# A change to a kernel

A Trainium2 kernel in raw Bass. Each change is traced through the code before it is run; then its result is given, and at the end why.

## The inputs

From the reference program:

~~~python
kernel_name = 'mk_gnn_resnorm_d4_gnn_r8_561e7b'
~~~

The reference program's inputs, by name, type and shape:

~~~text
x: float32 [12500, 16]
src: int32 [412500]
dst: int32 [412500]
edge_attr_16: float32 [412500, 16]
edge_type_8: int32 [412500]
L0_gnn_edge_emb: float32 [8, 256]
L0_gnn_w_ih: float32 [48, 16]
L0_gnn_w_hh: float32 [48, 16]
L0_gnn_b_ih: float32 [48]
L0_gnn_b_hh: float32 [48]
L1_gnn_We: float32 [16, 256]
L1_gnn_be: float32 [256]
L1_gnn_bias: float32 [16]
L2_gnn_W1: float32 [8, 16, 16]
L2_gnn_root1: float32 [16, 16]
L2_gnn_b1: float32 [16]
L2_gnn_W2: float32 [8, 16, 16]
L2_gnn_root2: float32 [16, 16]
L2_gnn_b2: float32 [16]
L3_gnn_W1: float32 [64, 32]
L3_gnn_b1: float32 [64]
L3_gnn_W2: float32 [16, 64]
L3_gnn_b2: float32 [16]
~~~

## The kernel

This version passes the check below. Parts that the changes do not touch are left out, as marked.

~~~python
from contextlib import ExitStack, contextmanager
import concourse.bass as bass
import concourse.mybir as mybir
import numpy as np
F32, I32, BF16 = mybir.dt.float32, mybir.dt.int32, mybir.dt.bfloat16
F16, F8 = mybir.dt.float16, mybir.dt.float8e4
ALU = mybir.AluOpType
ACT = mybir.ActivationFunctionType
AX = mybir.AxisListType
P = 128
N_NODES = 12500
N_EDGES = 412500
D = 16
TYPES = 8
BLOCKS = -(-N_NODES // P)
NODE_PAD = BLOCKS * P
JUNK = NODE_PAD - 1
LAST_NODES = N_NODES - (BLOCKS - 1) * P
REAL_TILES = -(-N_EDGES // P)
LOAD_GROUPS = -(-REAL_TILES // P)
TILES = LOAD_GROUPS * P
LAST_FULL = N_EDGES // P - (LOAD_GROUPS - 1) * P
LAST_EDGES = N_EDGES % P
# ... lines 24 to 31 stand in the diff
SELF = GROUPS
NT = GROUPS + 1
BATCH = 10
BATCHES = NT // BATCH
SPREAD = 3
HOTS = GROUPS * SPREAD + 1
SLOTS = QUADS * P * NT
TRASH = SLOTS + TILES * P
RW = D + 5
ST_SEL = HOTS * P
ST_KIND = ST_SEL + NT * P
ST_CODE = ST_KIND + NT * 8
ST_SELT = ST_CODE + NT * 4
ST_BYTES = ST_SELT + NT * P
NOWHERE = 1000000.0
SHARE = 11
# ... lines 48 to 51 left out
AW = D + 1
# ... lines 53 to 56 left out
BOUNDED = "a block's range ends with the last tile, and a step or two of pads follow"
# ... lines 58 to 60 left out
    sb = lambda name, shape, dt=F32: ctx.enter_context(nc.sbuf_tensor(name, shape, dt))
# ... lines 62 to 70 left out
    m.upper_b = sb("upper_b", [P, P], BF16)
    m.ones_b = sb("ones_b", [P, P], BF16)
# ... lines 73 to 77 left out
    m.node = sb("node", [P, BLOCKS])
    m.code_of = sb("code_of", [P, SPREAD])
# ... lines 80 to 83 left out
    m.last = sb("last", [1, BLOCKS], I32)
# ... lines 85 to 104 left out
    sb = lambda name, shape, dt=F32: ctx.enter_context(nc.sbuf_tensor(name, shape, dt))
# ... lines 106 to 111 left out
def stage_semaphores(nc, prefix):
    with ExitStack() as ctx:
        used = []
        def sem(name):
            used.append(ctx.enter_context(nc.semaphore(f"{prefix}_{name}")))
# ... lines 117 to 123 left out
def load_and_constants(nc, m, e, a, tables, rec, spills):
    with ExitStack() as ctx:
        sb = lambda name, shape, dt=F32: ctx.enter_context(nc.sbuf_tensor(name, shape, dt))
        pb = lambda name, shape: ctx.enter_context(nc.psum_tensor(name, shape, F32))
        sem = ctx.enter_context(stage_semaphores(nc, "load"))
        raw = [sb(f"raw{n}", [P, LOAD_GROUPS, P], I32) for n in range(3)]
        row = [sb(f"row{n}", [P, P]) for n in range(3)]
        wih = sb("wih", [D, 3 * D])
        emb = sb("emb", [D, TYPES * D])
        ia, ib, ic = (r[:, :, :].rearrange("p j t -> p (j t)") for r in raw)
        wide_zero = sb("wide_zero", [P, NT * RW])
        tmin = sb("tmin", [P, LOAD_GROUPS])
        tmax = sb("tmax", [P, LOAD_GROUPS])
        tnum = sb("tnum", [P, LOAD_GROUPS])
        tback = sb("tback", [P, LOAD_GROUPS])
# ... lines 139 to 144 stand in the diff
        odd = sb("odd", [1, 2], I32)
        need = sb("need", [1, QUADS, Q])
        start_tile = sb("start_tile", [1, QUADS, Q])
        limit = sb("limit", [1, QUADS])
        sofar = [sb(f"sofar{n}", [1, QUADS + 1]) for n in range(2)]
        ps_w = pb("ps_w", [P, 3 * D])
        ps_t = [pb(f"ps_t{n}", [P, P]) for n in range(3)]
# ... lines 152 to 158 left out
        rows_ready, cols_in_psum, cols_taken, w0_in_psum, ends_ready, ends_in_psum, span_ready, span_in_psum = (
            sem(n) for n in ("rows_ready", "cols_in_psum", "cols_taken", "w0_in_psum", "ends_ready", "ends_in_psum",
# ... lines 161 to 163 left out
        with nc.Block() as block:
            @block.sync
            def _(sp):
                ids = (a["src"], a["dst"], a["edge_type_8"])
                full = (LOAD_GROUPS - 1) * P * P
                for n in range(3):
                    sp.dma_start(raw[n][:, 0:LOAD_GROUPS - 1, :],
                                 ids[n][0:full].rearrange("(j t e) -> t j e", t=P, e=P)).then_inc(ids_in, 16)
# ... lines 172 to 197 left out
            def small_loads():
# ... lines 199 to 227 left out
                for p in range(3):
                    for side in range(2):
                        at = (3 * side + p) * (D + 1)
                        for n in range(2):
                            part = (n + side) % 2
                            yield m.w3s[at:at + D, n * HID:(n + 1) * HID], a["w3_1_t"][part * D:(part + 1) * D, :]
            n_w[0] = len(list(small_loads()))
            @block.scalar
            def _(act):
                act.wait_ge(zeros_made, 5)
                for out, in_ in small_loads():
# ... lines 239 to 247 stand in the diff
            @block.gpsimd
            def _(pool):
# ... lines 250 to 294 left out
            def _(dve):
                v = nc.vector
                count = [0]
                def link(ins):
                    count[0] += 1
                    ins.then_inc(dve_step, 1)
                    dve.wait_ge(dve_step, count[0])
# ... lines 302 to 346 left out
                link(v.tensor_scalar(span_i[:, 2:3], span[:, 3:4], float(C - 1), float(C), ALU.add, ALU.max))
                link(v.tensor_scalar(span_i[:, 2:3], span_i[:, 2:3], C.bit_length() - 1, None, ALU.arith_shift_right))
# ... lines 349 to 351 left out
                dve.wait_ge(span_in_psum, 1)
                v.tensor_copy(start_tile[:, :, :].rearrange("a n q -> a (n q)")[:, 0:BLOCKS], ps_s[0:1, 1, 0:BLOCKS])
# ... lines 354 to 360 stand in the diff
                    d, old, new = 1 << n, sofar[n & 1], sofar[1 - (n & 1)]
                    v.tensor_copy(new[:, 0:d], old[:, 0:d])
                    link(v.tensor_tensor(new[:, d:QUADS + 1], old[:, d:QUADS + 1], old[:, 0:QUADS + 1 - d], ALU.add))
                link(v.tensor_copy(m.quad_steps[0:1, 0:QUADS + 1], sofar[1][:, :]))
                link(v.tensor_scalar(odd[:, 1:2], m.quad_steps[0:1, QUADS:QUADS + 1], RING, None, ALU.add))
                v.tensor_scalar(m.quad_steps[0:1, QUADS + 1:QUADS + 2], odd[:, 1:2], -RING, None, ALU.bitwise_and)
# ... lines 367 to 369 left out
                link(v.tensor_scalar(odd[:, 0:1], total, 1, None, ALU.bitwise_and))
                link(v.tensor_tensor(total, total, odd[:, 0:1], ALU.add))
                v.tensor_scalar(m.last[0:1, :], m.steps[0:1, 1:BLOCKS + 1], 1.0, None, ALU.subtract)
# ... lines 373 to 403 stand in the diff
                v.memset(m.ones_b[:, :], 1.0)
def sort_pass(nc, m, e, attr, rec, stream, tail):
    with ExitStack() as ctx:
        sb = lambda n, shape, dt=F32: ctx.enter_context(nc.sbuf_tensor(f"sort_{n}", shape, dt))
        pb = lambda n, shape: ctx.enter_context(nc.psum_tensor(f"sort_{n}", shape, F32))
        sem = ctx.enter_context(stage_semaphores(nc, "sort"))
        ring = sb("ring", [P, RING, Q, C, RW])
# ... lines 411 to 452 stand in the diff
            return i0, i1
        def first_tiles(eng, n):
            return [eng.value_load(m.quad_tile0[0:1, bass.ds(n, 1), q:q + 1].squeeze(1), min_val=0, max_val=REAL_TILES - 1)
                    for q in range(Q)]
        def all_steps(eng):
            i0 = eng.value_load(m.quad_steps[0:1, QUADS:QUADS + 1], min_val=1, max_val=1 << 20)
            i1 = eng.value_load(m.quad_steps[0:1, QUADS + 1:QUADS + 2], min_val=RING, max_val=1 << 20)
            return i0, i1
        def tiles(at, n):
            return bass.ds(nc.s_assert_within(at, 0, TILES - n, skip_runtime_bounds_check_because=BOUNDED), n)
        def local(i, i0):
            return nc.s_assert_within(i - i0, 0, TILES // C, skip_runtime_bounds_check_because=BOUNDED) & LOCAL
        def place_of(i):
            return bass.ds(i & (RING - 1), 1)
        def hots(h):
            return made[:, h, :].bitcast(F8)
        with nc.Block() as block:
            @block.sync
            def _(sp):
                rows = attr.rearrange("(t p) f -> p t f", p=P)
                def load_attrs(n):
                    i0, i1 = quad_range(sp, n)
                    t0 = first_tiles(sp, n)
# ... lines 476 to 485 stand in the diff
                    sp.sem_inc(sp_passed, 1)
                    sp.wait_ge(built, b + 1)
                    sp.sem_inc(sp_passed, 1)
# ... lines 489 to 491 left out
                def store(b, h):
                    sp.wait_ge(built, b + 1 + 2)
                    sp.sem_inc(sp_passed, 1)
                    sp.wait_ge(stored, b * 32 + 64)
                    sp.sem_inc(sp_passed, 1)
                    sp.dma_start(stream[bass.ds(b, 1), :, :].squeeze(0), made[:, h, 0:ST_CODE // 2]).then_inc(stored, 16)
                    sp.dma_start(tail[bass.ds(b, 1), :, :].squeeze(0), made[:, h, ST_CODE // 2:]).then_inc(stored, 16)
                def move_blocks(n, blocks):
                    _, i1 = quad_range(sp, n)
                    sp.wait_ge(scattered, i1 + RING)
                    sp.sem_inc(sp_passed, 1)
                    load_records(n * Q, n, 0)
                    load_records(n * Q + 1, n, 1)
                    for q in range(blocks):
                        store(n * Q + q, q & 1)
# ... lines 507 to 516 stand in the diff
                    n = sp.value_load(m.spill[0:1, Q + 1 + q:Q + 2 + q], min_val=0, max_val=TILES * P)
                    at = nc.s_assert_within(n + SLOTS, 0, TRASH, skip_runtime_bounds_check_because=BOUNDED)
                    sp.dma_start(rec[q][bass.ds(at, P), :], zero_rec[:, :]).then_inc(wiped, 16)
                sp.wait_ge(wiped, 16 * Q)
                sp.wait_ge(stored, (BLOCKS + 2) * 32)
            @block.gpsimd
            def _(pool):
# ... lines 524 to 530 stand in the diff
                        for c in range(C):
                            for q in range(Q):
                                pool.wait_ge(landed[q], u * (16 * C) + (s * C + c) * 16)
                                pool.sem_inc(passed, 1)
                                nc.gpsimd.indirect_dma_start(
                                    out=rec[q], out_offset=bass.IndirectOffsetOnAxis(ap=idx[:, s, q, c:c + 1], axis=0),
                                    in_=ring[:, s, q, c, :], in_offset=None).then_inc(landed[q], 16)
                            if c == 0:
                                pool.sem_inc(scattered, 1)
                for q in range(Q):
                    pool.wait_ge(landed[q], end * (16 * C))
                pool.sem_inc(scattered, 1)
# ... lines 543 to 577 stand in the diff
                def count(a):
# ... lines 579 to 598 stand in the diff
                    count(i0 + n)
                    with pe.Fori(i0, i1) as i:
                        count(i + n + 1)
                        count_late(i)
                def turn(b, h):
                    pe.wait_ge(codes_made, b + 1)
                    for n in range(NT // 2):
                        pe.wait_ge(rows_taken, b * (NT // 2) + n + 1)
# ... lines 607 to 610 left out
                        last.then_inc(rows_ready, 1)
                one_quad(0)
                with pe.Fori(0, QUADS - 1) as n:
                    one_quad(n + 1)
                    for q in range(Q):
                        turn(n * Q + q, q & 1)
                for b in range((QUADS - 1) * Q, BLOCKS):
                    turn(b, b & 1)
# ... lines 619 to 624 stand in the diff
                v.tensor_copy(none[:, :], m.trash_row[:, :].to_broadcast([P, Q * C])).then_inc(ring_made, 1)
                v.tensor_scalar(row_first[:, :], m.first[:, 0:QUADS], float(NT), None, ALU.mult).then_inc(ring_made, 1)
                for q in range(Q):
                    v.tensor_scalar(key_bias[:, :, q], m.minus_first[:, 0:QUADS], 3.0 * NT, -float(q * P * NT), ALU.mult, ALU.add)\
                        .then_inc(ring_made, 1)
                dve.wait_ge(ring_made, 5 + Q)
# ... lines 631 to 646 stand in the diff
                    my_keys = keys[:, place_of(i), :, :].squeeze(1)
                    done = [0]
                    def made_one(ins):
                        done[0] += 1
                        ins.then_inc(step, 1)
                        return done[0]
# ... lines 653 to 666 stand in the diff
                    n_rank = made_one(v.tensor_reduce(rank[:, :, :], before[:, :, :, :], AX.X, ALU.add))
                    need(n_inside)
                    n_here = made_one(v.scalar_tensor_tensor(here[:, :, :], off[:, :, :], float(NT), inside[:, :, :],
                                                             ALU.is_lt, ALU.mult))
                    need(n_rank)
                    v.tensor_scalar(late[:, :, :], rank[:, :, :], float(P), None, ALU.is_ge).then_inc(late_made, 1)
                    n_slot = made_one(v.scalar_tensor_tensor(slot[:, :, :], rank[:, :, :], float(NT), my_keys, ALU.mult, ALU.add))
# ... lines 674 to 686 left out
                    dve.wait_ge(scattered, i + 1)
# ... lines 688 to 690 left out
                def one_quad(n):
                    i0, i1 = quad_range(dve, n)
# ... lines 693 to 696 left out
                    dve.wait_ge(base_made, n + 1)
# ... lines 698 to 701 left out
                    dve.sem_inc(taken, 1)
                def build(b, h):
                    now = hots(h)
# ... lines 705 to 708 left out
                    v.tensor_scalar(dst_lo[:, h, :], recb[:, h, :, D + 2:D + 3].squeeze(2), m.minus_first[:, bass.ds(b, 1)],
                                    None, ALU.add).then_inc(step_b, 1)
                    dve.wait_ge(stored, b * 32 + 32)
                    dve.sem_inc(dve_passed, 1)
                    v.tensor_copy(made[:, h, ST_CODE // 2:ST_SELT // 2].bitcast(F32), recb[:, h, :, D + 1:D + 2].squeeze(2))
                    v.tensor_tensor(now[:, ST_KIND:ST_CODE].rearrange("p (j t) -> p j t", t=TYPES),
                                    m.iota[:, 1:1 + TYPES].unsqueeze(1).to_broadcast([P, NT, TYPES]),
                                    recb[:, h, :, D + 3:D + 4].to_broadcast([P, NT, TYPES]), ALU.is_equal, saturate=False)
                    dve.wait_ge(step_b, b + 1)
                    dve.sem_inc(dve_passed, 1)
                    for q in range(BATCHES):
                        js = slice(q * BATCH, (q + 1) * BATCH)
                        v.tensor_tensor(now[:, ST_SEL + q * BATCH * P:ST_SEL + (q + 1) * BATCH * P]
                                        .rearrange("p (j n) -> p j n", n=P),
# ... lines 723 to 746 stand in the diff
                    one_quad(n + 1)
                    for q in range(Q):
                        build(n * Q + q, q & 1)
                i0, i1 = all_steps(dve)
                with dve.Fori(i0, i1) as i:
                    dve.wait_ge(scattered, i + 1)
                    v.tensor_copy(idx[:, place_of(i), :, :].squeeze(1).rearrange("p q c -> p (q c)"), none[:, :])\
# ... lines 754 to 756 left out
                v.tensor_scalar(spill_f[:, :], late_base[0:1, :], float(P - 1 - SLOTS), float(P), ALU.add, ALU.max)\
                    .then_inc(base_made, 1)
                v.tensor_scalar(m.spill[:, Q + 1:2 * Q + 1], late_base[0:1, :], float(SLOTS), None, ALU.subtract)\
                    .then_inc(spill_made, 1)
                dve.wait_ge(base_made, QUADS + 1)
                v.tensor_copy(spill_i[:, :], spill_f[:, :]).then_inc(base_made, 1)
                dve.wait_ge(base_made, QUADS + 2)
                v.tensor_scalar(spill_i[:, :], spill_i[:, :], 7, None, ALU.logical_shift_right).then_inc(base_made, 1)
                dve.wait_ge(base_made, QUADS + 3)
                v.tensor_copy(spill_sum[0][:, :], spill_i[:, :]).then_inc(base_made, 1)
                dve.wait_ge(base_made, QUADS + 4)
                v.tensor_copy(spill_sum[1][:, 0:1], spill_sum[0][:, 0:1])
                v.tensor_tensor(spill_sum[1][:, 1:Q], spill_sum[0][:, 1:Q], spill_sum[0][:, 0:Q - 1], ALU.add).then_inc(base_made, 1)
                dve.wait_ge(base_made, QUADS + 5)
                v.tensor_copy(spill_sum[0][:, 0:2], spill_sum[1][:, 0:2])
                v.tensor_tensor(spill_sum[0][:, 2:Q], spill_sum[1][:, 2:Q], spill_sum[1][:, 0:Q - 2], ALU.add).then_inc(base_made, 1)
                dve.wait_ge(base_made, QUADS + 6)
                v.tensor_copy(m.spill[:, 1:Q + 1], spill_sum[0][:, :])
def spill_pass(nc, m, name, rec, table, sums, wide, by_attr):
    cols = wide * D + (0 if by_attr else TYPES)
    with ExitStack() as ctx:
        sb = lambda n, shape, dt=F32: ctx.enter_context(nc.sbuf_tensor(f"{name}_{n}", shape, dt))
        pb = lambda n, shape: ctx.enter_context(nc.psum_tensor(f"{name}_{n}", shape, F32))
# ... lines 780 to 787 left out
        place = sb("place", [P, 1])
# ... lines 789 to 792 left out
        src_ready, turned, same_made, outer_made, sums_ready, place_made, out_ready, step, passed = (
# ... lines 794 to 800 left out
        with nc.Block() as block:
            @block.sync
            def _(sp):
                n = count(sp)
                for q in range(Q):
                    with sp.Fori(n[q], n[q + 1]) as i:
                        sp.wait_ge(out_ready, i + 1)
                        sp.sem_inc(passed, 1)
                        at = nc.s_assert_within((i - n[q]) * P + SLOTS, 0, TRASH, skip_runtime_bounds_check_because=BOUNDED)
# ... lines 810 to 875 left out
def kind_pass(nc, m, name, stream, spilled, share, by_count=None, count=False, weights=(), width=D):
# ... lines 877 to 879 left out
    with ExitStack() as ctx:
        sb = lambda n, shape, dt=F32: ctx.enter_context(nc.sbuf_tensor(f"{name}_{n}", shape, dt))
        pb = lambda n, shape: ctx.enter_context(nc.psum_tensor(f"{name}_{n}", shape, F32))
# ... lines 883 to 885 left out
        full = [sb(f"full{n}", [P, BATCH, cols_all], BF16) for n in range(2)]
# ... lines 887 to 906 left out
        with nc.Block() as block:
# ... lines 908 to 928 left out
            def _(pool):
                g = nc.gpsimd
                with nc.Fori(0, BLOCKS, 2, engines=[pool.engine], hint_back_edge=True) as pair:
                    b = nc.s_assert_within(pair, 0, BLOCKS - 2, skip_runtime_bounds_check_because=EVEN)
                    for h in range(2):
                        now = bass.ds((b + h) * SHARE + share * SHARE * BLOCKS, SHARE)
# ... lines 935 to 944 left out
            def _(pe):
                mm = nc.tensor.matmul
                def gather(b, q, h):
                    now = hots(h)
# ... lines 949 to 951 left out
                    for n in range(BATCH):
                        j = q * BATCH + n
                        spread = SPREAD if j < GROUPS else 1
                        for k in range(spread):
                            at = j * SPREAD + k
                            rows = m.own48[:, (5 * j >> 1) + k, :, :] if j < GROUPS else own_rows[:, h, :, :]
                            last = mm(got[q & 1][:, n * 3 * D:(n + 1) * 3 * D], now[:, at * P:(at + 1) * P],
                                      rows, start=k == 0, stop=k == spread - 1)
                    last.then_inc(gathered, 1)
                def scatter(b, q, h):
                    now = hots(h)
# ... lines 963 to 1076 left out
        sb = lambda n, shape, dt=F32: ctx.enter_context(nc.sbuf_tensor(f"{name}_{n}", shape, dt))
        pb = lambda n, shape: ctx.enter_context(nc.psum_tensor(f"{name}_{n}", shape, F32))
# ... lines 1079 to 1259 left out
        sb = lambda n, shape, dt=F32: ctx.enter_context(nc.sbuf_tensor(f"{name}_{n}", shape, dt))
        sem = ctx.enter_context(stage_semaphores(nc, name))
        tmp = [sb(f"tmp{n}", [P, BLOCKS, D]) for n in range(4)]
        one = [sb(f"one{n}", [P, BLOCKS]) for n in range(2)]
# ... lines 1264 to 1271 left out
                def link(ins):
                    count[0] += 1
                    ins.then_inc(step, 1)
                    dve.wait_ge(step, count[0])
# ... lines 1276 to 1303 left out
def relu_pass(nc, m, table_out):
    h_ready, h_out = m.dma_sem("h_ready"), m.dma_sem("h_out")
    with nc.sbuf_tensor("h_keep", [P, BLOCKS, D], F32) as keep, nc.Block() as block:
# ... lines 1307 to 1348 left out
        sb = lambda n, shape, dt=F32: ctx.enter_context(nc.sbuf_tensor(f"x4_{n}", shape, dt))
        pb = lambda n, shape: ctx.enter_context(nc.psum_tensor(f"x4_{n}", shape, F32))
# ... lines 1351 to 1370 left out
        place = sb("place", [P, 2])
# ... lines 1372 to 1376 left out
        rows = pb("rows", [P, 4, P])
# ... lines 1378 to 1383 left out
        LINKS = 17
# ... lines 1385 to 1458 left out
                    def link(ins):
                        done[0] += 1
                        ins.then_inc(step, 1)
                        dve.wait_ge(step, i * LINKS + done[0])
# ... lines 1463 to 1501 left out
def slot_sheaf_pass(nc, m, stream, tail):
# ... lines 1503 to 1505 left out
    SUB = 4
    NS = NT // SUB
    with ExitStack() as ctx:
        sb = lambda n, shape, dt=F32: ctx.enter_context(nc.sbuf_tensor(f"sheaf_{n}", shape, dt))
        pb = lambda n, shape: ctx.enter_context(nc.psum_tensor(f"sheaf_{n}", shape, F32))
# ... lines 1511 to 1553 left out
        LINKS = 10
# ... lines 1555 to 1561 left out
        with nc.Block() as block:
# ... lines 1563 to 1654 left out
            def _(pe):
# ... lines 1656 to 1718 left out
                def all_sums(start):
                    for n, bank in enumerate(by_src + [acc_bank]):
                        for c in range(2):
                            last = mm(bank[:, c * 256:(c + 1) * 256], m.zeros[:, 0:P], m.zeros[:, 0:256], start=start, stop=not start,
                                      skip_group_check=True)
# ... lines 1724 to 1757 left out
            def _(dve):
                v = nc.vector
                made = [0]
                def link(ins):
                    made[0] += 1
                    ins.then_inc(parts_made, 1)
                    dve.wait_ge(parts_made, made[0])
# ... lines 1765 to 1787 left out
                for p in range(3):
                    at = p * (D + 1)
# ... lines 1790 to 1810 left out
                def compute(n, k):
# ... lines 1812 to 1818 left out
                    flat = lambda t: t.rearrange("p k n d -> p k (n d)")
# ... lines 1820 to 1847 left out
                def transposed_hots(n, q, h, k):
                    dve.wait_ge(summed, n + 1)
                    code = st[h][:, ST_CODE // 2:ST_SELT // 2].bitcast(F32)
# ... lines 1851 to 1939 left out
def gnn_kernel(nc, a, out):
# ... lines 1941 to 1947 left out
    spills = [dram(f"spill{n}", (NODE_PAD + P, AW * D if n == 1 else TYPES * D + TYPES)) for n in range(4)]
    with ExitStack() as ctx:
        m = memory(nc, ctx)
# ... lines 1951 to 1960 stand in the diff
        split_pass(nc, m, "s0", first=True)
        spill_pass(nc, m, "x0", rec, tables[0], spills[0], TYPES, False)
        kind_pass(nc, m, "e0", stream, spills[0], 0, count=True, weights=(m.w0a[:, :], m.w0x[:, :]), width=4 * D)
# ... lines 1964 to 2003 left out
~~~

## The check

Each version is built for the chip and then run in the instruction-level simulator with its race detector on. The run must end, and the outputs must be finite and agree with the reference within bounds. A version can fail by a data race, a semaphore race, a deadlock, NaN or inf, wrong values, a read of memory that it has not written, or a refusal by the build. The simulator fills memory that was never written with NaN and refuses most reads of bytes that still belong to an earlier tile.

## Change 1, to the kernel above

~~~diff
--- before.py
+++ after.py
@@ -24,8 +24,8 @@
 G = 4
 Q = 4
 QUADS = -(-BLOCKS // Q)
-C = 2
-RING = 16
+C = 4
+RING = 8
 ATTR_TILES = TILES
 GROUP = 320
 GROUPS = N_NODES // GROUP
@@ -139,6 +139,7 @@
         has = sb("has", [P, BLOCKS, LOAD_GROUPS])
         has2 = sb("has2", [P, BLOCKS, LOAD_GROUPS])
         fa = sb("fa", [P, TILES])
+        src_i = sb("src_i", [P, TILES], I32)
         ends = sb("ends", [P, 2, BLOCKS])
         span = sb("span", [BLOCKS, 8])
         span_i = sb("span_i", [BLOCKS, 4], I32)
@@ -239,9 +240,11 @@
                     act.dma_start(out, in_).then_inc(w_in, 16)
                 def group(j):
                     act.wait_ge(cols_in_psum, j + 1)
-                    nc.scalar.copy(e.src_i[:, bass.ds(j * P, P)], ps_t[0][:, :])
-                    nc.scalar.copy(e.dst_f[:, bass.ds(j * P, P)], ps_t[1][:, :])
-                    nc.scalar.activation(e.kind[:, bass.ds(j * P, P)], ps_t[2][:, :], ACT.Copy, bias=1.0).then_inc(cols_taken, 1)
+                    field = lambda n: e.fields[:, bass.ds(j * P, P), n:n + 1].squeeze(2)
+                    nc.scalar.copy(src_i[:, bass.ds(j * P, P)], ps_t[0][:, :])
+                    nc.scalar.copy(field(3), ps_t[0][:, :])
+                    nc.scalar.copy(field(1), ps_t[1][:, :])
+                    nc.scalar.activation(field(2), ps_t[2][:, :], ACT.Copy, bias=1.0).then_inc(cols_taken, 1)
                 with act.Fori(0, LOAD_GROUPS) as j:
                     group(j)
                 act.wait_ge(w_in, 16 * n_w[0])
@@ -354,7 +357,7 @@
                 link(v.tensor_copy(need[:, :, :].rearrange("a n q -> a (n q)")[:, 0:BLOCKS], ps_s[0:1, 2, 0:BLOCKS]))
                 v.memset(sofar[0][:, 0:1], 0.0)
                 link(v.tensor_reduce(sofar[0][:, 1:QUADS + 1], need[:, :, :], AX.X, ALU.max))
-                link(v.tensor_scalar(limit[:, :], sofar[0][:, 1:QUADS + 1], -float(C), float(TILES), ALU.mult, ALU.add))
+                link(v.tensor_scalar(limit[:, :], sofar[0][:, 1:QUADS + 1], -float(C), float(TILES - C), ALU.mult, ALU.add))
                 v.tensor_tensor(m.quad_tile0[:, :, :], start_tile[:, :, :],
                                 limit[:, :].unsqueeze(2).to_broadcast([1, QUADS, Q]), ALU.min)
                 for n in range(5):
@@ -373,31 +376,31 @@
                 v.tensor_scalar(m.steps[0:1, BLOCKS + 1:BLOCKS + 2], total, 2.0, None, ALU.subtract)
                 v.tensor_scalar(m.steps[0:1, BLOCKS + 2:BLOCKS + 3], total, 4.0, None, ALU.subtract)
                 dve.wait_ge(cols_taken, LOAD_GROUPS)
-                link(v.tensor_scalar(ia, e.src_i[:, :], P - 1, None, ALU.bitwise_and))
+                link(v.tensor_scalar(ia, src_i[:, :], P - 1, None, ALU.bitwise_and))
                 link(v.tensor_copy(m.src_lo[:, :], ia))
-                link(v.tensor_scalar(ib, e.src_i[:, :], 7, None, ALU.logical_shift_right))
+                link(v.tensor_scalar(ib, src_i[:, :], 7, None, ALU.logical_shift_right))
                 link(v.tensor_copy(m.src_hi[:, :], ib))
-                link(v.tensor_scalar(ib, e.src_i[:, :], 6, None, ALU.logical_shift_right))
+                link(v.tensor_scalar(ib, src_i[:, :], 6, None, ALU.logical_shift_right))
                 link(v.tensor_scalar(ib, ib, 205, None, ALU.mult))
                 link(v.tensor_scalar(ib, ib, 10, None, ALU.logical_shift_right))
                 link(v.tensor_scalar(ib, ib, GROUPS - 1, None, ALU.min))
                 link(v.tensor_scalar(ic, ib, 5, None, ALU.mult))
                 link(v.tensor_scalar(ic, ic, 1, None, ALU.logical_shift_right))
                 link(v.tensor_scalar(ic, ic, P, None, ALU.mult))
-                link(v.tensor_tensor(ic, e.src_i[:, :], ic, ALU.subtract))
-                link(v.tensor_tensor(e.key[:, :], e.src_i[:, :], e.dst_f[:, :], ALU.is_equal))
+                link(v.tensor_tensor(ic, src_i[:, :], ic, ALU.subtract))
+                link(v.tensor_tensor(e.key[:, :], src_i[:, :], e.fields[:, :, 1], ALU.is_equal))
                 link(v.tensor_tensor(ia, ia, ic, ALU.subtract))
                 link(v.tensor_scalar(fa[:, :], ib, -1.0, float(SELF), ALU.mult, ALU.add))
                 link(v.tensor_tensor(ia, ia, e.key[:, :], ALU.mult))
                 link(v.tensor_tensor(ic, ic, ia, ALU.add))
-                link(v.tensor_scalar(e.code[:, :], ic, 1.0, None, ALU.add))
+                link(v.tensor_scalar(e.fields[:, :, 0], ic, 1.0, None, ALU.add))
                 link(v.tensor_tensor(fa[:, :], fa[:, :], e.key[:, :], ALU.mult))
                 link(v.tensor_tensor(fa[:, :], fa[:, :], ib, ALU.add))
-                link(v.tensor_copy(ia, e.dst_f[:, :]))
+                link(v.tensor_copy(ia, e.fields[:, :, 1]))
                 link(v.tensor_scalar(ia, ia, 7, None, ALU.logical_shift_right))
                 link(v.tensor_scalar(e.key[:, :], ia, float(P * NT), None, ALU.mult))
                 link(v.tensor_tensor(e.key[:, :], e.key[:, :], fa[:, :], ALU.add))
-                link(v.tensor_scalar(fa[:, :], e.dst_f[:, :], float(N_NODES), NOWHERE, ALU.is_ge, ALU.mult))
+                link(v.tensor_scalar(fa[:, :], e.fields[:, :, 1], float(N_NODES), NOWHERE, ALU.is_ge, ALU.mult))
                 link(v.tensor_tensor(e.key[:, :], e.key[:, :], fa[:, :], ALU.add))
                 link(v.tensor_copy(m.ident_h[:, :], m.ident[:, :]))
                 link(v.tensor_copy(m.upper_b[:, :], m.upper[:, :]))
@@ -411,42 +414,45 @@
         idx = sb("idx", [P, RING, Q, C], I32)
         keys = sb("keys", [P, RING, Q, C])
         key_bias = sb("key_bias", [P, QUADS, Q])
-        attrs = sb("attrs", [P, 4, Q, C, D])
-        hot = sb("hot", [P, 2, Q, C, NT], BF16)
+        hot_all = sb("hot", [P, 2, 2, Q // 2 * (C + 1) * NT], BF16)
+        hots_of = hot_all[:, :, :, 0:Q // 2 * C * NT].rearrange("p a w (q c g) -> p a w q c g", q=Q // 2, c=C)
         row_first = sb("row_first", [P, QUADS])
         row = sb("row", [P, NT])
         base = sb("base", [P, Q, NT])
         before = sb("before", [P, Q, C, NT])
         rank, off, inside, here, slot, part, over = (
             sb(n, [P, Q, C]) for n in ("rank", "off", "inside", "here", "slot", "part", "over"))
-        late = sb("late", [P, Q, C], BF16)
+        late_wide = sb("late", [P, Q * (C + 1)], BF16)
+        late = late_wide[:, 0:Q * C].rearrange("p (q c) -> p q c", q=Q)
         late_base = sb("late_base", [P, Q])
         none = sb("none", [P, Q * C], I32)
         recb = sb("recb", [P, 2, NT, RW])
         code = sb("code", [P, 2, 2, NT], F16)
+        rows_sb = sb("rows_sb", [P, 2, NT, P], F16)
         dst_lo = sb("dst_lo", [P, 2, NT])
         made = sb("made", [P, 2, ST_BYTES // 2], BF16)
         spill_f = sb("spill_f", [1, Q])
         spill_i = sb("spill_i", [1, Q], I32)
         spill_sum = [sb(f"spill_sum{k}", [1, Q]) for k in range(2)]
         zero_rec = sb("zero_rec", [P, RW])
-        ps_count = pb("ps_count", [P, 2, 512])
-        ps_before = ps_count[:, :, 0:Q * C * NT].rearrange("p a (q c g) -> p a q c g", q=Q, c=C)
-        ps_total = ps_count[:, :, Q * C * NT:Q * C * NT + Q * NT].rearrange("p a (q g) -> p a q g", q=Q)
+        HALF = Q // 2
+        ps_count = pb("ps_count", [P, 2, 2, 512])
+        ps_before = ps_count[:, :, :, 0:HALF * C * NT].rearrange("p a w (q c g) -> p a w q c g", q=HALF, c=C)
+        ps_total = ps_count[:, :, :, HALF * C * NT:HALF * C * NT + HALF * NT].rearrange("p a w (q g) -> p a w q g", q=HALF)
         ps_late_all = pb("ps_late", [P, 512])
         ps_late = ps_late_all[:, 0:Q * C].rearrange("p (q c) -> p q c", q=Q)
         ps_late_total = ps_late_all[:, Q * C:Q * C + Q]
         ps_rows = pb("ps_rows", [P, 2, 4, P])
         (keys_ready, fields_ready, idx_ready, scattered, hot_made, counted, taken, late_made, late_counted, step,
          rows_ready, rows_taken, codes_made, built, passed, sp_passed, base_made, ring_made, spill_made, step_b,
-         dve_passed) = (
+         dve_passed, rows_used) = (
             sem(n) for n in (
                 "keys_ready", "fields_ready", "idx_ready", "scattered", "hot_made", "counted", "taken", "late_made",
                 "late_counted", "step", "rows_ready", "rows_taken", "codes_made", "built", "passed", "sp_passed",
-                "base_made", "ring_made", "spill_made", "step_b", "dve_passed"))
+                "base_made", "ring_made", "spill_made", "step_b", "dve_passed", "rows_used"))
         landed = [m.dma_sem(f"sort_landed{q}") for q in range(Q)]
         attr_in, rec_in, stored, wiped = (m.dma_sem(f"sort_{n}") for n in ("attr_in", "rec_in", "stored", "wiped"))
-        LINKS = 11
+        LINKS = 12
         def quad_range(eng, n):
             i0 = eng.value_load(m.quad_steps[0:1, bass.ds(n, 1)], min_val=0, max_val=1 << 20)
             i1 = eng.value_load(m.quad_steps[0:1, bass.ds(n + 1, 1)], min_val=1, max_val=1 << 20)
@@ -476,10 +482,10 @@
                     with sp.Fori(i0, i1) as i:
                         sp.wait_ge(attr_in, i * (16 * Q))
                         sp.sem_inc(sp_passed, 1)
-                        sp.wait_ge(fields_ready, i + 1)
+                        sp.wait_ge(scattered, i + 1)
                         sp.sem_inc(sp_passed, 1)
                         for q in range(Q):
-                            sp.dma_start(attrs[:, bass.ds(i & 3, 1), q, :, :].squeeze(1),
+                            sp.dma_start(ring[:, place_of(i), q, :, 0:D].squeeze(1),
                                          rows[:, tiles(t0[q] + local(i, i0) * C, C), :]).then_inc(attr_in, 16)
                 def load_records(b, n, q):
                     sp.wait_ge(rec_in, b * 16)
@@ -507,10 +513,19 @@
                         if q + 2 < blocks:
                             load_records(n * Q + q + 2, n, q + 2)
                 sp.sem_inc(stored, 64)
+                sp.wait_ge(ring_made, 5 + Q)
                 load_attrs(0)
                 with sp.Fori(0, QUADS - 1) as n:
                     load_attrs(n + 1)
                     move_blocks(n, Q)
+                i0, i1 = all_steps(sp)
+                with sp.Fori(i0, i1) as i:
+                    sp.wait_ge(attr_in, i * (16 * Q))
+                    sp.sem_inc(sp_passed, 1)
+                    sp.wait_ge(scattered, i + 1)
+                    sp.sem_inc(sp_passed, 1)
+                    for q in range(Q):
+                        sp.dma_start(ring[:, place_of(i), q, :, 0:D].squeeze(1), rows[:, 0:C, :]).then_inc(attr_in, 16)
                 move_blocks(QUADS - 1, BLOCKS - (QUADS - 1) * Q)
                 sp.wait_ge(spill_made, 1)
                 for q in range(Q):
@@ -524,7 +539,9 @@
                 _, end = all_steps(pool)
                 with pool.Fori(0, end, RING) as u:
                     for s in range(RING):
-                        pool.wait_ge(fields_ready, u + s + 5)
+                        pool.wait_ge(fields_ready, u + s + 1)
+                        pool.sem_inc(passed, 1)
+                        pool.wait_ge(attr_in, u * (16 * Q) + (s + 1) * (16 * Q))
                         pool.sem_inc(passed, 1)
                         pool.wait_ge(idx_ready, u + s + 1)
                         pool.sem_inc(passed, 1)
@@ -543,35 +560,46 @@
             @block.scalar
             def _(act):
                 act.sem_inc(scattered, RING - 1)
-                act.sem_inc(fields_ready, 4)
                 act.wait_ge(ring_made, 5 + Q)
-                with act.Fori(0, QUADS) as n:
+                def make_keys(n, i, tile, t0):
+                    for q in range(Q):
+                        last = nc.scalar.activation(keys[:, place_of(i), q, :].squeeze(1), e.key[:, tiles(t0[q] + tile, C)],
+                                                    ACT.Identity, bias=key_bias[:, bass.ds(n, 1), q:q + 1].squeeze(1))
+                    last.then_inc(keys_ready, 1)
+                def prepare(n):
                     i0, i1 = quad_range(act, n)
                     t0 = first_tiles(act, n)
+                    act.wait_ge(scattered, i0 + 1)
+                    if not isinstance(n, int):
+                        act.wait_ge(hot_made, i0 + n)
+                    make_keys(n, i0, 0, t0)
                     with act.Fori(i0, i1) as i:
-                        place = place_of(i)
-                        act.wait_ge(scattered, i + 1)
                         for q in range(Q):
                             now = tiles(t0[q] + local(i, i0) * C, C)
-                            last = nc.scalar.activation(keys[:, place, q, :].squeeze(1), e.key[:, now], ACT.Identity,
-                                                        bias=key_bias[:, bass.ds(n, 1), q:q + 1].squeeze(1))
-                        last.then_inc(keys_ready, 1)
-                        for q in range(Q):
-                            now = tiles(t0[q] + local(i, i0) * C, C)
-                            at = lambda f: ring[:, place, q, :, f:f + 1].squeeze(1).squeeze(2)
-                            nc.scalar.copy(at(D + 1), e.code[:, now])
-                            nc.scalar.copy(at(D + 2), e.dst_f[:, now])
-                            nc.scalar.copy(at(D + 3), e.kind[:, now])
-                            nc.scalar.copy(at(D + 4), e.src_i[:, now])
-                        act.wait_ge(attr_in, i * (16 * Q) + 16 * Q)
-                        nc.scalar.copy(ring[:, place, :, :, 0:D].squeeze(1), attrs[:, bass.ds(i & 3, 1), :, :, :].squeeze(1))\
-                            .then_inc(fields_ready, 1)
-                i0, i1 = all_steps(act)
-                with act.Fori(i0, i1) as i:
-                    act.wait_ge(scattered, i + 1)
-                    nc.scalar.copy(keys[:, place_of(i), :, :].squeeze(1).rearrange("p q c -> p (q c)"), none[:, :])\
-                        .then_inc(keys_ready, 1)
-                    nc.scalar.copy(ring[:, place_of(i), 0, :, 0:1].squeeze(1).squeeze(2), e.code[:, 0:C]).then_inc(fields_ready, 1)
+                            last = nc.scalar.copy(ring[:, place_of(i), q, :, D + 1:D + 5].squeeze(1), e.fields[:, now, :])
+                        last.then_inc(fields_ready, 1)
+                        act.wait_ge(scattered, i + 2)
+                        make_keys(n, i + 1, local(i + 1, i0) * C, t0)
+                def pads():
+                    i0, i1 = all_steps(act)
+                    with act.Fori(i0, i1) as i:
+                        act.wait_ge(scattered, i + 1)
+                        nc.scalar.copy(ring[:, place_of(i), 0, :, D + 1:D + 5].squeeze(1), e.fields[:, 0:C, :]).then_inc(fields_ready, 1)
+                def take_rows(b):
+                    for n in range(NT // 2):
+                        what, at = n // (NT // 4), 4 * (n % (NT // 4))
+                        act.wait_ge(rows_ready, b * (NT // 2) + n + 1)
+                        if n % (NT // 4) == 0:
+                            act.wait_ge(rows_used, b * 2 + what + 1)
+                        nc.scalar.copy(rows_sb[:, what, at:at + 4, :], ps_rows[:, n & 1, :, :]).then_inc(rows_taken, 1)
+                prepare(0)
+                with act.Fori(0, QUADS - 1) as n:
+                    prepare(n + 1)
+                    for q in range(Q):
+                        take_rows(n * Q + q)
+                pads()
+                for b in range((QUADS - 1) * Q, BLOCKS):
+                    take_rows(b)
             @block.tensor
             def _(pe):
                 mm = nc.tensor.matmul
@@ -579,20 +607,24 @@
                     now = bass.ds(a & 1, 1)
                     pe.wait_ge(hot_made, a + 1)
                     pe.wait_ge(taken, a + 1)
-                    one = lambda c: hot[:, now, :, c, :].squeeze(1)
-                    mm(ps_before[:, now, :, :, :].squeeze(1), m.upper_b[:, :], hot[:, now, :, :, :].squeeze(1),
-                       start=True, stop=False, skip_group_check=True)
-                    mm(ps_before[:, now, :, 1, :].squeeze(1), m.ones_b[:, :], one(0), start=False, stop=True,
-                       skip_group_check=True)
-                    for c in range(C):
-                        last = mm(ps_total[:, now, :, :].squeeze(1), m.ones_b[:, :], one(c), start=c == 0, stop=c == C - 1)
+                    for w in range(2):
+                        one = lambda c: hots_of[:, now, w, :, c, :].squeeze(1)
+                        mm(ps_count[:, now, w, 0:HALF * C * NT + HALF * NT].squeeze(1), m.upper_b[:, :],
+                           hot_all[:, now, w, :].squeeze(1), start=True, stop=False, skip_group_check=True)
+                        for c in range(C):
+                            for later in range(c + 1, C):
+                                mm(ps_before[:, now, w, :, later, :].squeeze(1), m.ones_b[:, :], one(c), start=False, stop=True,
+                                   skip_group_check=True)
+                            last = mm(ps_total[:, now, w, :, :].squeeze(1), m.ones_b[:, :], one(c), start=False, stop=c == C - 1,
+                                      skip_group_check=True)
                     last.then_inc(counted, 1)
                 def count_late(i):
                     pe.wait_ge(late_made, i + 1)
-                    mm(ps_late, m.upper_b[:, :], late[:, :, :], start=True, stop=False, skip_group_check=True)
-                    mm(ps_late[:, :, 1], m.ones_b[:, :], late[:, :, 0], start=False, stop=True, skip_group_check=True)
+                    mm(ps_late_all[:, 0:Q * (C + 1)], m.upper_b[:, :], late_wide[:, :], start=True, stop=False, skip_group_check=True)
                     for c in range(C):
-                        last = mm(ps_late_total, m.ones_b[:, :], late[:, :, c], start=c == 0, stop=c == C - 1)
+                        for later in range(c + 1, C):
+                            mm(ps_late[:, :, later], m.ones_b[:, :], late[:, :, c], start=False, stop=True, skip_group_check=True)
+                        last = mm(ps_late_total, m.ones_b[:, :], late[:, :, c], start=False, stop=c == C - 1, skip_group_check=True)
                     last.then_inc(late_counted, 1)
                 def one_quad(n):
                     i0, i1 = quad_range(pe, n)
@@ -619,6 +651,8 @@
             @block.vector
             def _(dve):
                 v = nc.vector
+                v.memset(hot_all[:, :, :, :], 0.0)
+                v.memset(late_wide[:, :], 0.0)
                 v.memset(ring[:, :, :, :, :], 1.0).then_inc(ring_made, 1)
                 v.memset(late_base[:, :], float(SLOTS)).then_inc(ring_made, 1)
                 v.memset(zero_rec[:, :], 0.0).then_inc(ring_made, 1)
@@ -631,16 +665,18 @@
                 dve.sem_inc(counted, 2)
                 dve.sem_inc(taken, 2)
                 dve.sem_inc(rows_taken, 2)
+                dve.sem_inc(rows_used, 2)
                 dve.sem_inc(built, 2)
                 def find(i, n):
                     a = i + n
                     now = bass.ds(a & 1, 1)
                     dve.wait_ge(counted, a + 1)
-                    dve.wait_ge(keys_ready, i + 1)
-                    v.tensor_tensor(hot[:, now, :, :, :].squeeze(1).rearrange("p q c g -> p (q c) g"),
-                                    keys[:, place_of(i), :, :].squeeze(1).rearrange("p q c -> p (q c)")
-                                    .unsqueeze(2).to_broadcast([P, Q * C, NT]),
-                                    row[:, :].unsqueeze(1).to_broadcast([P, Q * C, NT]), ALU.is_equal).then_inc(hot_made, 1)
+                    dve.wait_ge(keys_ready, a + 1)
+                    shape = [P, 2, HALF * C, NT]
+                    v.tensor_tensor(hot_all[:, now, :, 0:HALF * C * NT].squeeze(1).rearrange("p w (k g) -> p w k g", g=NT),
+                                    keys[:, place_of(i), :, :].squeeze(1).rearrange("p (w q) c -> p w (q c)", w=2)
+                                    .unsqueeze(3).to_broadcast(shape),
+                                    row[:, :].unsqueeze(1).unsqueeze(1).to_broadcast(shape), ALU.is_equal).then_inc(hot_made, 1)
                 def place(i, n):
                     a = i + n
                     now = bass.ds(a & 1, 1)
@@ -653,14 +689,18 @@
                     def need(number):
                         dve.wait_ge(step, i * LINKS + number)
                     dve.wait_ge(counted, a + 3)
-                    n_before = made_one(v.tensor_tensor(
-                        before[:, :, :, :], ps_before[:, now, :, :, :].squeeze(1),
-                        base[:, :, :].unsqueeze(2).to_broadcast([P, Q, C, NT]), ALU.add))
+                    halves = lambda x: x.rearrange("p (w q) c g -> p w q c g", w=2)
+                    for w in range(2):
+                        n_before = made_one(v.tensor_tensor(
+                            halves(before[:, :, :, :])[:, w, :, :, :], ps_before[:, now, w, :, :, :].squeeze(1),
+                            base[:, w * HALF:(w + 1) * HALF, :].unsqueeze(2).to_broadcast([P, HALF, C, NT]), ALU.add))
                     n_off = made_one(v.tensor_scalar(off[:, :, :], my_keys, row[:, 0:1], None, ALU.subtract))
                     need(n_before)
-                    v.tensor_tensor(base[:, :, :], base[:, :, :], ps_total[:, now, :, :].squeeze(1), ALU.add).then_inc(taken, 1)
-                    n_mine = made_one(v.tensor_tensor(before[:, :, :, :], before[:, :, :, :], hot[:, now, :, :, :].squeeze(1),
-                                                      ALU.mult))
+                    v.tensor_tensor(base[:, :, :].rearrange("p (w q) g -> p w q g", w=2),
+                                    base[:, :, :].rearrange("p (w q) g -> p w q g", w=2),
+                                    ps_total[:, now, :, :, :].squeeze(1), ALU.add).then_inc(taken, 1)
+                    flat = before[:, :, :, :].rearrange("p (w q) c g -> p w (q c g)", w=2)
+                    n_mine = made_one(v.tensor_tensor(flat, flat, hot_all[:, now, :, 0:HALF * C * NT].squeeze(1), ALU.mult))
                     need(n_off)
                     n_inside = made_one(v.tensor_scalar(inside[:, :, :], off[:, :, :], 0.0, None, ALU.is_ge))
                     need(n_mine)
@@ -723,24 +763,21 @@
                                         m.iota[:, :].unsqueeze(1).to_broadcast([P, BATCH, P]),
                                         dst_lo[:, h, js].unsqueeze(2).to_broadcast([P, BATCH, P]), ALU.is_equal, saturate=False)
                     hot3 = now[:, 0:GROUPS * SPREAD * P].rearrange("p (j k n) -> p j k n", k=SPREAD, n=P)
-                    for n in range(NT // 4):
-                        dve.wait_ge(rows_ready, b * (NT // 2) + n + 1)
+                    for w in range(2):
+                        j0, j1 = w * NT // 2, min((w + 1) * NT // 2, GROUPS)
+                        dve.wait_ge(rows_taken, b * (NT // 2) + (w + 1) * (NT // 8) + 2)
                         dve.sem_inc(dve_passed, 1)
-                        full = min(4, GROUPS - 4 * n)
                         for k in range(SPREAD):
-                            last = v.tensor_scalar(hot3[:, 4 * n:4 * n + full, k, :], ps_rows[:, n & 1, 0:full, :],
-                                                   m.code_of[:, k:k + 1], None, ALU.is_equal, saturate=False)
-                        if full < 4:
-                            last = v.tensor_scalar(now[:, (HOTS - 1) * P:HOTS * P], ps_rows[:, n & 1, full, :],
-                                                   m.code_of[:, 0:1], None, ALU.is_equal, saturate=False)
-                        last.then_inc(rows_taken, 1)
-                    for n in range(NT // 4, NT // 2):
-                        dve.wait_ge(rows_ready, b * (NT // 2) + n + 1)
-                        dve.sem_inc(dve_passed, 1)
-                        at = ST_SELT + (n - NT // 4) * 4 * P
-                        v.tensor_scalar(now[:, at:at + 4 * P], ps_rows[:, n & 1, :, :].rearrange("p k n -> p (k n)"),
-                                        m.node[:, 0:1], None, ALU.is_equal, saturate=False).then_inc(rows_taken, 1)
+                            last = v.tensor_scalar(hot3[:, j0:j1, k, :], rows_sb[:, 0, j0:j1, :], m.code_of[:, k:k + 1], None,
+                                                   ALU.is_equal, saturate=False)
+                    last = v.tensor_scalar(now[:, (HOTS - 1) * P:HOTS * P], rows_sb[:, 0, SELF, :], m.code_of[:, 0:1], None,
+                                           ALU.is_equal, saturate=False)
+                    last.then_inc(rows_used, 1)
                     dve.wait_ge(rows_taken, b * (NT // 2) + NT // 2 + 2)
+                    dve.sem_inc(dve_passed, 1)
+                    v.tensor_scalar(now[:, ST_SELT:ST_SELT + NT * P], rows_sb[:, 1, :, :].rearrange("p j n -> p (j n)"),
+                                    m.node[:, 0:1], None, ALU.is_equal, saturate=False).then_inc(rows_used, 1)
+                    dve.wait_ge(rows_used, b * 2 + 4)
                     dve.sem_inc(built, 1)
                 one_quad(0)
                 with dve.Fori(0, QUADS - 1) as n:
@@ -1951,10 +1988,7 @@
         with ExitStack() as edges:
             e = type("EdgeKeys", (), {})()
             e.key = edges.enter_context(nc.sbuf_tensor("key", [P, TILES], F32))
-            e.code = edges.enter_context(nc.sbuf_tensor("code", [P, TILES], F16))
-            e.kind = edges.enter_context(nc.sbuf_tensor("kind", [P, TILES], BF16))
-            e.src_i = edges.enter_context(nc.sbuf_tensor("src_i", [P, TILES], I32))
-            e.dst_f = edges.enter_context(nc.sbuf_tensor("dst_f", [P, TILES], F32))
+            e.fields = edges.enter_context(nc.sbuf_tensor("fields", [P, TILES, 4], F32))
             load_and_constants(nc, m, e, a, tables, rec, spills + sums)
             sort_pass(nc, m, e, a["attr"], rec, stream, tail)
         memory_after_sort(nc, ctx, m)
~~~

### Trace

1. Hunks in order.
- Constants: C 2→4, RING 16→8.
- Load stage: `src_i` becomes a load-stage buffer. ACT fills it and `e.fields` columns 3, 1 and 2.
- `limit` now starts from TILES-C. The DVE key chain reads `src_i` and `e.fields`.
- Sort buffers: `attrs` goes; `hot_all`, `late_wide` and `rows_sb` arrive. `ps_count` becomes [P,2,2,512]. Semaphore `rows_used` is new and LINKS is 12.
- SP: attribute DMAs write `ring` directly, after `scattered`; a `ring_made` wait and a pad loop are new.
- Pool: `fields_ready` u+s+1, plus an `attr_in` wait.
- ACT: `prepare`, `pads`, `take_rows`.
- PE: `count` in two halves, `count_late` widened.
- DVE: two memsets, `find` and `place` in halves, `build` from `rows_sb`.
- Kernel: `e.fields` [P,TILES,4] F32 replaces four arrays.

2. Sizes. GROUPS=12500//320=39, NT=40, BLOCKS=98, QUADS=25, TILES=26*128=3328, REAL_TILES=3223. A half holds 2*4*40=320 counts plus 80 totals, 400 columns, under 512. `ps_count` takes 4 banks, `ps_late` 1 and `ps_rows` 2: 7 of 8. `hot_all`'s last dim is 2*5*40=400, which matches the slice 0:400. `late_wide` is 20 and `ps_late_all[:, 0:20]` is 16+4. All shapes agree.

3. Does the wide matmul leave correct has_written bits? It runs with `start=True` over columns 0..399 of one bank. Columns 320..399 receive upper times the zero tail, so they hold 0 with bits set. Then ones@one(c) is added for each later column, and totals accumulate over c=0..3. The PSUM page of the Trainium skill says a first matmul clears bits over the bank and later ones add where bits are set, so one start per bank is right. `find` writes only 0:320, so the tail keeps the memset. The memset precedes every `hot_made` increment on DVE's queue, and the `ring_made` wait stands between. The late count has the same form.

4. Load fields. The copy moves `e.fields[:, now, :]` into D+1:D+5. Field 0 is code, 1 dst, 2 kind and 3 src, the same as the old D+1..D+4. ACT writes columns 3, 1 and 2 before `cols_taken`, DVE waits for LOAD_GROUPS, and column 0 comes from the chain. No column is left unwritten. Integer ids up to 12500 are exact in F32.

5. Is ring slot reuse safe with RING=8? `scattered` starts at 7. Pool adds one after the c==0 pass of step j, whose `landed` waits prove steps 0..j-1 complete. Waiting for i+1 needs j=i-7, so steps to i-8 are complete: exactly the slot's former user. SP waits this before each DMA. ACT waits i0+1 at first, then i+2 before the next trip. DMA writes 0:D and ACT D+1:D+5, which are disjoint; column D keeps 1.0. SP now waits `ring_made` 5+Q, so the ring memset cannot overwrite attributes.

6. Can `attr_in` be met early? SP waits i*64 before issuing step i's four DMAs, so only one step is in flight. Pool's u*64+(s+1)*64 is step i's full total: 64 for i=0, 512 for i=7. The count is unambiguous. `fields_ready` lost both its initial 4 and Pool's +4, which balances.

7. Keys. Quad n makes i0..i1 inclusive, so the running count matches a=i+n and `keys_ready` a+1. For quad 0 with i0=0, i1=9: ten keys, a=0..9. Quad 1 rewrites the slot of step 9: does the extra `find` still read it? That find has a=9 and leaves `hot_made` at 10; ACT waits i0+n=10. Ordered. `place` stops at i1-1. The other slot uses are covered by `scattered` i+2, since DVE reads keys before `idx_ready`.

8. Bounds of the extra key read: tile t0+steps*C with C more. `limit` is TILES-C-steps*C, so the end is at most 3328. When the minimum shifts a quad back, its range ends at 3324, still past 3223, so no edge is lost. With C=4 the shift is by 2, taken from `C.bit_length() - 1`. The value of LOCAL is left out.

9. `place` steps. There were 11 numbered instructions; n_before is now two, giving 12. `need(n_before)` takes the second number, so both halves finish before `base` changes. Banks [now,0] and [now,1] are read after `counted` a+3, and PE reuses them after `taken`. The base update's views are [P,2,2,40] on all three operands. `flat` is [P,2,320] against the hot slice [P,2,320]. Only one tensor input comes from PSUM in each.

10. `take_rows` against `build`, b=0. PE's n needs `rows_taken` n+1 with 2 preset, so take n-2 is done and bank n&1 is free. DVE w=0 reads j 0..19 after 5+2=7, that is takes 0..4. w=1 reads 20..38 after 12, takes 0..9; SELF=39 lies in take 9. The last part waits 22, all twenty. `rows_used` starts at 2: ACT's b=0 waits are 1 and 2, and b=1 waits are 3 and 4, met by build 0's two increments. DVE ends on b*2+4=4 before `built`. At b=97: waits 195 and 196, final 198. Consistent. F16 holds the codes exactly, since `code` was F16 already. ACT and DVE touch different PSUM banks.

11. Deadlock? In loop n, ACT runs prepare(n+1) and then take_rows(n); DVE, PE and SP run in the same order. `move_blocks(n)` waits i1+8, Pool's step i1 in quad n+1, whose attributes, fields and idx are produced before any block work. At the tail, end=(steps+8)&-8, giving one to eight pads. SP's last pad needs Pool step end-8, at most `steps`, the first pad; ACT and DVE issue that before blocks 96 and 97. SP's pads stand before the last `move_blocks`, so Pool receives every `attr_in` it waits for: no cycle.

12. Space. In load, `e` is 66560 bytes, raw 39936, `src_i` and `fa` 26624, the two `has` 20384 and `wide_zero` 3360: near 157 KB before `m`. In sort, `made` is 51648, `rows_sb` 20480, ring 10752 and recb 6720, near 97 KB with the rest, plus `e`: about 164 KB. Most of `m` is left out, so the total cannot be formed. The stage maximum leaves some 48 KB, which stays the main unproved point.

13. Weighing. No printed line gives a race, wrong count or cycle. The riskiest new access is SP's DMA straight into `ring`, closed by `sp.wait_ge(scattered, i + 1)` on one side and Pool's `attr_in` wait on the other. The remaining risk is a build refusal for space. A pass is forecast.

Verdict before the run: it passes the check (chance of passing: 77 in 100).

### Result

The version passed the check. It also gave the right result on a Trainium2 chip.

## Why change 1 passed

A near version failed with a semaphore race:

~~~text
SemaphoreRace: Pool (I-1019) waits for semaphore $146 sort_attr_in >= 64, which can be met by SP (I-524) (incremented it to 16), SP (I-537) (incremented it to 32), SP (I-550) (incremented it to 48), SP (I-563) (incremented it to 64) and also by SP (I-563) (incremented it to 64), SP (I-524) (incremented it to 80), SP (I-537) (incremented it to 96), SP (I-550) (incremented it to 112): on hardware the wait may pass after either.
~~~

From that version to this one (the hunks that bear on the fault; 4 others are left out):

~~~diff
--- before.py
+++ after.py
@@ -481,4 +481,6 @@
                     t0 = first_tiles(sp, n)
                     with sp.Fori(i0, i1) as i:
+                        sp.wait_ge(attr_in, i * (16 * Q))
+                        sp.sem_inc(sp_passed, 1)
                         sp.wait_ge(scattered, i + 1)
                         sp.sem_inc(sp_passed, 1)
~~~

The most fragile place is the counting of attribute loads. SP now sends four DMAs per step straight into `ring`, all on one semaphore, and Pool starts scattering on `pool.wait_ge(attr_in, u * (16 * Q) + (s + 1) * (16 * Q))`. That total identifies step i only if no DMA of step i+1 has been issued before all four of step i have landed. `sp.wait_ge(attr_in, i * (16 * Q))`, ahead of the DMAs of each trip, ensures this: step 1 is issued only at 64, so 64 means step 0 whole.

The near version lacked that wait in `load_attrs` and had only `sp.wait_ge(scattered, i + 1)`. With `scattered` preset to `RING - 1` = 7, this holds nothing back for the first seven trips. Its message shows the four SP DMAs (I-524, I-537, I-550, I-563) reaching 16 to 64, and the first three of these ids (I-524, I-537, I-550) in what is likely the next trip reaching 80, 96 and 112. Pool's wait for 64 could be met by either set.

The deciding rule is in the message and also on the Trainium skill's DMA page: two DMAs in flight that share a semaphore can fill each other's count, since the engines finish independently. The near version on a chip: not run.

The trace in hindsight. The forecast was right. Step 6 decided it: it asked whether `attr_in` "can be met early" and closed it with SP's wait for i*64; its 64 for step 0 and 512 for step 7 recount correctly. Step 7's "DVE reads keys before `idx_ready`" rests partly on left-out lines, as does step 9's total of 12 numbered instructions. Step 8 left the value of LOCAL open, and step 12 could not total the space because most of `m` is left out. The result settles that the build finds room and that the check passes with these values; the chip run gave the right result as well.

To carry over. When DMAs of successive loop trips increment one semaphore and another engine waits for one trip's total, check that before each trip the issuing queue waits for the previous total, or for something ordered after the other engine's wait for it. A wait for a free ring slot, preset for several slots, does not do this.
